# First raw-Bass version of the fused two-layer block (masked attention with projection and layer norms, then adjacency product with linear and layer norm), software-pipelined over batch elements on five engines

A Trainium2 kernel in raw Bass, reviewed for correctness before it was run.

## The reference

~~~python
import numpy as np
import jax
import jax.numpy as jnp
def _softmax(x, axis=-1):
    return jax.nn.softmax(x, axis=axis)
def _gelu(x):
    return jax.nn.gelu(x, approximate=True)
def _silu(x):
    return jax.nn.silu(x)
def _sigmoid(x):
    return jax.nn.sigmoid(x)
def _layernorm(x, axis=-1, eps=1e-05):
    m = jnp.mean(x, axis=axis, keepdims=True)
    v = jnp.var(x, axis=axis, keepdims=True)
    return (x - m) / jnp.sqrt(v + eps)
def _scatter_add(tgt, idx, src, axis=0):
    return tgt.at[idx].add(src)
def _segment_sum(src, seg, n):
    return jax.ops.segment_sum(src, seg, n)
kernel_name = 'mk_adj_resnorm_d2_adj_r2_de4f29'
def setup_inputs(seed: int=0):
    np.random.seed(seed)
    _w = jnp.asarray
    def _rec_inputs():
        import jax
        import jax.numpy as jnp
        _gk = jax.random.key(seed)
        x = 7.34e-05 + 1 * jax.random.normal(jax.random.fold_in(_gk, 1), (64, 128, 256), jnp.float32)
        _a = jax.random.bernoulli(jax.random.fold_in(_gk, 2), 0.015625, (128, 128))
        _a = jnp.logical_or(_a, jnp.swapaxes(_a, -1, -2))
        _a = jnp.logical_or(_a, jnp.eye(128, dtype=bool))
        _af = _a.astype(jnp.float32)
        adj = _af
        return (x, adj)
    x, adj = _rec_inputs()
    def _L0_gnn_setup():
        import jax, jax.numpy as jnp
        import numpy as np
        B, N, D, H = (16, 1025, 256, 8)
        LN_EPS = 1e-05
        def _make_mask(key, n):
            n_proto = n - 1
            adj = jax.random.bernoulli(key, 0.03, (n_proto, n_proto)).astype(jnp.float32)
            adj = jnp.clip(adj + adj.T + jnp.eye(n_proto, dtype=jnp.float32), 0.0, 1.0)
            mask = jnp.zeros((n, n), dtype=jnp.float32)
            mask = mask.at[0, :].set(1.0).at[:, 0].set(1.0)
            mask = mask.at[1:, 1:].set(adj)
            return mask
        key = jax.random.key(seed)
        ks = jax.random.split(key, 7)
        s = 1.0 / np.sqrt(D)
        return {'x': jax.random.normal(ks[0], (B, N, D), dtype=jnp.float32), 'w_qkv': jax.random.uniform(ks[1], (D, 3 * D), dtype=jnp.float32, minval=-s, maxval=s), 'w_proj': jax.random.uniform(ks[2], (D, D), dtype=jnp.float32, minval=-s, maxval=s), 'b_proj': jnp.zeros((D,), dtype=jnp.float32), 'ln_gamma': jnp.ones((D,), dtype=jnp.float32), 'ln_beta': jnp.zeros((D,), dtype=jnp.float32), 'attn_mask': _make_mask(ks[3], N)}
    _L0_gnn_all = _L0_gnn_setup()
    _L0_gnn_in = {k: v for k, v in _L0_gnn_all.items() if k in ('w_qkv', 'w_proj', 'b_proj', 'ln_gamma', 'ln_beta')}
    del _L0_gnn_all
    def _L1_gnn_setup():
        import jax, jax.numpy as jnp
        import numpy as np
        B, N, D, O = (8, 2048, 256, 256)
        key = jax.random.key(seed)
        k1, k2, k3, k4 = jax.random.split(key, 4)
        x = jax.random.normal(k1, (B, N, D), dtype=jnp.float32)
        adj = jax.random.uniform(k2, (N, N), dtype=jnp.float32)
        weight = jax.random.normal(k3, (D, O), dtype=jnp.float32) * 0.02
        bias = jax.random.normal(k4, (O,), dtype=jnp.float32) * 0.02
        return {'x': x, 'adj': adj, 'weight': weight, 'bias': bias}
    _L1_gnn_all = _L1_gnn_setup()
    _L1_gnn_in = {k: v for k, v in _L1_gnn_all.items() if k in ('weight', 'bias')}
    del _L1_gnn_all
    return {'x': x, 'adj': adj, 'L0_gnn_w_qkv': _L0_gnn_in['w_qkv'], 'L0_gnn_w_proj': _L0_gnn_in['w_proj'], 'L0_gnn_b_proj': _L0_gnn_in['b_proj'], 'L0_gnn_ln_gamma': _L0_gnn_in['ln_gamma'], 'L0_gnn_ln_beta': _L0_gnn_in['ln_beta'], 'L1_gnn_weight': _L1_gnn_in['weight'], 'L1_gnn_bias': _L1_gnn_in['bias']}
def reference(x, adj, L0_gnn_w_qkv, L0_gnn_w_proj, L0_gnn_b_proj, L0_gnn_ln_gamma, L0_gnn_ln_beta, L1_gnn_weight, L1_gnn_bias):
    import jax
    import jax.numpy as jnp
    def _L0_gnn_ref(x, w_qkv, w_proj, b_proj, ln_gamma, ln_beta, attn_mask):
        import jax, jax.numpy as jnp
        import numpy as np
        B, N, D, H = (16, 1025, 256, 8)
        LN_EPS = 1e-05
        def _make_mask(key, n):
            n_proto = n - 1
            adj = jax.random.bernoulli(key, 0.03, (n_proto, n_proto)).astype(jnp.float32)
            adj = jnp.clip(adj + adj.T + jnp.eye(n_proto, dtype=jnp.float32), 0.0, 1.0)
            mask = jnp.zeros((n, n), dtype=jnp.float32)
            mask = mask.at[0, :].set(1.0).at[:, 0].set(1.0)
            mask = mask.at[1:, 1:].set(adj)
            return mask
        b, n, d = x.shape
        hd = d // H
        scale = hd ** (-0.5)
        qkv = (x @ w_qkv).reshape(b, n, 3, H, hd).transpose(2, 0, 3, 1, 4)
        q, k, v = (qkv[0], qkv[1], qkv[2])
        attn = jnp.einsum('bhnd,bhmd->bhnm', q, k) * scale
        attn = jnp.where(attn_mask[None, None] == 0, -jnp.inf, attn)
        attn = jax.nn.softmax(attn, axis=-1)
        o = jnp.einsum('bhnm,bhmd->bhnd', attn, v).transpose(0, 2, 1, 3).reshape(b, n, d)
        o = o @ w_proj + b_proj
        mu = jnp.mean(o, axis=-1, keepdims=True)
        var = jnp.mean(jnp.square(o - mu), axis=-1, keepdims=True)
        ln = (o - mu) * jax.lax.rsqrt(var + LN_EPS) * ln_gamma + ln_beta
        return o + ln
    def _L1_gnn_ref(x, adj, weight, bias):
        import jax, jax.numpy as jnp
        import numpy as np
        B, N, D, O = (8, 2048, 256, 256)
        y = jnp.einsum('nm,bmd->bnd', adj, x)
        out = jnp.einsum('bnd,do->bno', y, weight) + bias
        return out
    x = _layernorm(x + _L0_gnn_ref(x, L0_gnn_w_qkv, L0_gnn_w_proj, L0_gnn_b_proj, L0_gnn_ln_gamma, L0_gnn_ln_beta, adj), axis=-1)
    x = _layernorm(x + _L1_gnn_ref(x, adj, L1_gnn_weight, L1_gnn_bias), axis=-1)
    return x
_drawn_inputs = setup_inputs
def setup_inputs(seed=0):
    import zlib
    import numpy as np
    out = dict(_drawn_inputs(seed))
    spreads = {'L0_gnn_b_proj': (0.0, 0.1), 'L0_gnn_ln_gamma': (1.0, 0.2), 'L0_gnn_ln_beta': (0.0, 0.1)}
    factors = {'L1_gnn_bias': 4.446}
    for name, (base, spread) in spreads.items():
        noise = np.random.default_rng([zlib.crc32(name.encode()), seed]).standard_normal(out[name].shape)
        drawn = base * np.exp(spread * noise) if base else spread * noise
        out[name] = jnp.asarray(drawn.astype(out[name].dtype))
    for name, factor in factors.items():
        out[name] = (out[name] * factor).astype(out[name].dtype)
    return out
~~~

## The kernel

A first version; none has passed the check yet.

The kernel computes both graph layers for all 64 batch elements in one pass, with every weight and mask resident in SBUF and all ordering done by hand-placed semaphores. Elements move through a slot pipeline. Projections run once per pair, four heads share one 512-column score matmul through a block-diagonal K, and later slots finish the projection, the norms and the adjacency product. A register loop covers the steady pairs, with unrolled slots before and after it. QKV precision comes from a high/low float32r split with three product terms, and the mask is an additive 1e30 on negated scores, so a running minimum gives the softmax shift.

~~~python
import concourse.bass as bass
from concourse import mybir
from contextlib import ExitStack
F32 = mybir.dt.float32
F32R = mybir.dt.float32r
ALU = mybir.AluOpType
ACT = mybir.ActivationFunctionType
def gnn_block_kernel(nc, x, adj, w_qkv, w_proj, b_proj, gamma, beta, w_gnn, b_gnn, out):
    B, N, D = x.shape
    HD = 32
    H = D // HD
    KC = D // 128
    HC = H // KC
    PAIRS = B // 2
    SCALE = float(HD) ** -0.5
    EPS = 1e-5
    BLOCKED = 1e30
    HUGE = 3e38
    ctx = ExitStack()
    with ctx:
        def sb(name, shape, dt=F32):
            return ctx.enter_context(nc.sbuf_tensor(name, shape, dt))
        def bank(name):
            return ctx.enter_context(nc.psum_tensor(name, [128, 512], F32))
        def sem(name):
            return ctx.enter_context(nc.semaphore(name))
        wqkv = sb("wqkv", [128, KC, 3 * D])
        wqkv_hi = sb("wqkv_hi", [128, KC, 3 * D], F32R)
        wqkv_lo = sb("wqkv_lo", [128, KC, 3 * D], F32R)
        wproj = sb("wproj", [128, KC, D])
        wgnn = sb("wgnn", [128, KC, D])
        gamma_b = sb("gamma_b", [128, D])
        beta_b = sb("beta_b", [128, D])
        bias_rows = sb("bias_rows", [128, 2, D])
        bias_hi = sb("bias_hi", [128, 2, D], F32R)
        bias_lo = sb("bias_lo", [128, 2, D])
        bias_parts = sb("bias_parts", [128, 2, D], F32R)
        ones_f = sb("ones_f", [128, 128])
        ones_r = sb("ones_r", [128, 128], F32R)
        ident = sb("ident", [128, 128])
        adj_sb = sb("adj_sb", [128, N])
        adj_t = sb("adj_t", [128, N])
        block_add = sb("block_add", [128, N])
        minus_half = sb("minus_half", [128, 1])
        x_in = sb("x_in", [128, 2, D])
        xt_hi = sb("xt_hi", [128, KC, 2, N], F32R)
        xt_lo = sb("xt_lo", [128, KC, 2, N], F32R)
        q_t = sb("q_t", [128, KC, 2, N])
        k_t = sb("k_t", [128, KC, 2, N])
        k_diag = sb("k_diag", [128, KC, 2, HC, N])
        v_sb = sb("v_sb", [128, 2, D])
        x_plus_beta = sb("x_plus_beta", [128, B, D])
        probs = sb("probs", [128, 2, KC, HC, N])
        neg_max = sb("neg_max", [128, 2, H])
        row_sum = sb("row_sum", [128, 2, H])
        row_inv = sb("row_inv", [128, 2, H])
        probs_t = sb("probs_t", [128, 2, KC, HC, N])
        o_t = sb("o_t", [128, 2, KC, N])
        o_gamma = sb("o_gamma", [128, 2, D])
        o_plus_x = sb("o_plus_x", [128, 2, D])
        t_sb = sb("t_sb", [128, 2, D])
        x1 = sb("x1", [128, 2, D])
        y_t = sb("y_t", [128, 2, KC, N])
        u_sb = sb("u_sb", [128, 2, D])
        out_sb = sb("out_sb", [128, 2, D])
        o_raw, t_raw, u_raw = (sb(n, [128, 2, 6]) for n in ("o_raw", "t_raw", "u_raw"))
        o_mv, t_mv, u_mv = (sb(n, [128, 2, 2]) for n in ("o_mv", "t_mv", "u_mv"))
        o_ve, t_ve, u_ve = (sb(n, [128, 2, 1]) for n in ("o_ve", "t_ve", "u_ve"))
        o_rstd, t_rstd, u_rstd = (sb(n, [128, 2, 1]) for n in ("o_rstd", "t_rstd", "u_rstd"))
        scores = [bank("scores0"), bank("scores1")]
        trans = [bank("trans0"), bank("trans1")]
        kv_bank, qx_bank = bank("kv_bank"), bank("qx_bank")
        oy_bank, pw_bank = bank("oy_bank"), bank("pw_bank")
        x_loaded, k_diag_in, out_stored = sem("x_loaded"), sem("k_diag_in"), sem("out_stored")
        wqkv_in, adj_in, bias_in, beta_in = sem("wqkv_in"), sem("adj_in"), sem("bias_in"), sem("beta_in")
        gamma_in, wproj_in, wgnn_in = sem("gamma_in"), sem("wproj_in"), sem("wgnn_in")
        bias_zero, ident_zero, ident_made, kdiag_zero = (
            sem("bias_zero"), sem("ident_zero"), sem("ident_made"), sem("kdiag_zero"))
        half_made, hi_made, lo_made, bias_step = sem("half_made"), sem("hi_made"), sem("lo_made"), sem("bias_step")
        bias_made, ones_set, ones_made = sem("bias_made"), sem("ones_set"), sem("ones_made")
        adjt_done, adjt_made, mask_made = sem("adjt_done"), sem("adjt_made"), sem("mask_made")
        xt_done, xt_hi_made, xt_lo_made = sem("xt_done"), sem("xt_hi_made"), sem("xt_lo_made")
        k_done, k_made, q_done, q_made = sem("k_done"), sem("k_made"), sem("q_done"), sem("q_made")
        v_done, v_made, x_added = sem("v_done"), sem("v_made"), sem("x_added")
        s_done = [sem("s_done0"), sem("s_done1")]
        masked = [sem("masked0"), sem("masked1")]
        exp_done = [sem("exp_done0"), sem("exp_done1")]
        inv_made = [sem("inv_made0"), sem("inv_made1")]
        normed = [sem("normed0"), sem("normed1")]
        pt_done = [sem("pt_done0"), sem("pt_done1")]
        pt_made = [sem("pt_made0"), sem("pt_made1")]
        pv_done, ot_made, proj_done = sem("pv_done"), sem("ot_made"), sem("proj_done")
        o_stats, o_moments, o_scaled, o_summed = sem("o_stats"), sem("o_moments"), sem("o_scaled"), sem("o_summed")
        o_eps, o_rstd_made = sem("o_eps"), sem("o_rstd_made")
        t_made, t_stats, t_moments, t_eps, t_rstd_made = (
            sem("t_made"), sem("t_stats"), sem("t_moments"), sem("t_eps"), sem("t_rstd_made"))
        x1_made, y_done, yt_made, w_done = sem("x1_made"), sem("y_done"), sem("yt_made"), sem("w_done")
        u_made, u_stats, u_moments, u_eps, u_rstd_made = (
            sem("u_made"), sem("u_stats"), sem("u_moments"), sem("u_eps"), sem("u_rstd_made"))
        out_made = sem("out_made")
        def pair_slots(eng, slot):
            FIRST, LAST = 3, PAIRS - 2
            for q in range(-1, FIRST):
                slot(q, 0, False)
                slot(q, 1, False)
            with eng.Fori(FIRST, LAST) as q:
                slot(q, 0, True)
                slot(q, 1, True)
            for q in range(LAST, PAIRS + 2):
                slot(q, 0, False)
                slot(q, 1, False)
        def real(b, steady):
            return steady or 0 <= b < B
        def real_pair(q, steady):
            return steady or 0 <= q < PAIRS
        block = ctx.enter_context(nc.Block())
        @block.sync
        def _(sp):
            sp.dma_start(x_in[:], x[0:2].rearrange("b n d -> n b d")).then_inc(x_loaded, 16)
            sp.dma_start(wqkv[:], w_qkv.rearrange("(c p) e -> p c e", p=128)).then_inc(wqkv_in, 16)
            sp.dma_start(adj_sb[:], adj).then_inc(adj_in, 16)
            sp.wait_ge(bias_zero, 1)
            for n, b in enumerate((b_proj, b_gnn)):
                sp.dma_start(bias_rows[0:2, n, :], b.partition_broadcast(2)).then_inc(bias_in, 16)
            sp.dma_start(beta_b[:], beta.partition_broadcast(128)).then_inc(beta_in, 16)
            sp.dma_start(gamma_b[:], gamma.partition_broadcast(128)).then_inc(gamma_in, 16)
            sp.dma_start(wproj[:], w_proj.rearrange("(c p) e -> p c e", p=128)).then_inc(wproj_in, 16)
            sp.dma_start(wgnn[:], w_gnn.rearrange("(c p) e -> p c e", p=128)).then_inc(wgnn_in, 16)
            def slot(q, par, steady):
                t = 2 * q + par
                if real(t - 4, steady):
                    sp.wait_ge(out_made, t - 3)
                    sp.dma_start(out[bass.ds(t - 4, 1)].rearrange("b n d -> n (b d)"),
                                 out_sb[:, par]).then_inc(out_stored, 16)
                if par == 0 and real_pair(q + 2, steady):
                    sp.wait_ge(xt_done, q + 2)
                    sp.wait_ge(x_added, q + 2)
                    sp.dma_start(x_in[:], x[bass.ds(2 * q + 4, 2)].rearrange("b n d -> n b d")).then_inc(x_loaded, 16)
                if par == 1 and real_pair(q + 1, steady):
                    sp.wait_ge(kdiag_zero, 1)
                    sp.wait_ge(k_made, q + 2)
                    if steady or q >= 0:
                        sp.wait_ge(s_done[1], t + 1)
                    for g in range(HC):
                        rows = slice(32 * g, 32 * g + 32)
                        sp.dma_start(k_diag[rows, :, :, g, :].rearrange("p c b m -> p (c b) m"),
                                     k_t[rows].rearrange("p c b m -> p (c b) m")).then_inc(k_diag_in, 16)
            pair_slots(sp, slot)
            sp.wait_ge(out_stored, 16 * B)
        @block.gpsimd
        def _(pool):
            nc.gpsimd.memset(bias_rows[:], 0.0).then_inc(bias_zero, 1)
            nc.gpsimd.memset(ident[:], 0.0).then_inc(ident_zero, 1)
            pool.wait_ge(ident_zero, 1)
            nc.gpsimd.affine_select(out=ident[:], in_=ident[:], compare_op=ALU.not_equal, fill=1.0, base=0,
                                    pattern=[[-1, 128]], channel_multiplier=1).then_inc(ident_made, 1)
            nc.gpsimd.memset(k_diag[:], 0.0).then_inc(kdiag_zero, 1)
            nc.gpsimd.memset(minus_half[:], -0.5).then_inc(half_made, 1)
            pool.wait_ge(half_made, 1)
            pool.wait_ge(beta_in, 16)
            def rstd(moments, count, par, mv, with_eps, eps_made, dest, made):
                pool.wait_ge(half_made, 1)
                pool.wait_ge(moments, count)
                nc.gpsimd.tensor_scalar(with_eps[:, par], mv[:, par, 1:2], EPS, None, ALU.add).then_inc(eps_made, 1)
                pool.wait_ge(eps_made, count)
                nc.gpsimd.tensor_tensor(dest[:, par], with_eps[:, par], minus_half[:], ALU.pow).then_inc(made, 1)
            def normalise(t, par, c):
                pool.wait_ge(inv_made[c], t + 1)
                p = probs[:, par, c]
                nc.gpsimd.tensor_tensor(
                    p, p, row_inv[:, par, HC * c:HC * c + HC, None].to_broadcast([128, HC, N]),
                    ALU.mult).then_inc(normed[c], 1)
            def slot(q, par, steady):
                t = 2 * q + par
                if real(t - 2, steady):
                    rstd(o_moments, t - 1, par, o_mv, o_ve, o_eps, o_rstd, o_rstd_made)
                if par == 0 and real_pair(q + 1, steady):
                    pool.wait_ge(x_loaded, 16 * (q + 2))
                    nc.gpsimd.tensor_tensor(
                        x_plus_beta[:, bass.ds(2 * q + 2, 2)], x_in[:],
                        beta_b[:, None, :].to_broadcast([128, 2, D]), ALU.add).then_inc(x_added, 1)
                if real(t - 2, steady):
                    rstd(t_moments, t - 1, par, t_mv, t_ve, t_eps, t_rstd, t_rstd_made)
                if real(t, steady):
                    normalise(t, par, 0)
                if real(t - 3, steady):
                    rstd(u_moments, t - 2, 1 - par, u_mv, u_ve, u_eps, u_rstd, u_rstd_made)
                if real(t, steady):
                    normalise(t, par, 1)
            pair_slots(pool, slot)
        @block.scalar
        def _(act):
            act.wait_ge(wqkv_in, 16)
            nc.scalar.activation(wqkv_hi[:], wqkv[:], ACT.Copy).then_inc(hi_made, 1)
            act.wait_ge(adjt_done, 1)
            nc.scalar.activation(adj_t[:], trans[0][:, 0:N], ACT.Copy).then_inc(adjt_made, 1)
            def slot(q, par, steady):
                t = 2 * q + par
                if real(t - 3, steady):
                    act.wait_ge(y_done, t - 2)
                    nc.scalar.activation(y_t[:, 1 - par], oy_bank[:, 0:D].rearrange("p (c n) -> p c n", c=KC),
                                         ACT.Copy).then_inc(yt_made, 1)
                if real(t - 1, steady):
                    for c in range(KC):
                        act.wait_ge(pt_done[c], t)
                        nc.scalar.activation(probs_t[:, 1 - par, c], trans[c][:].rearrange("p (j n) -> p j n", j=HC),
                                             ACT.Copy).then_inc(pt_made[c], 1)
                for c in range(KC):
                    if real(t, steady):
                        act.wait_ge(masked[c], t + 1)
                        if steady or t >= 2:
                            act.wait_ge(pt_done[c], t - 1)
                        for j in range(HC):
                            h = HC * c + j
                            last = nc.scalar.activation(
                                probs[:, par, c, j], scores[c][:, j * N:j * N + N], ACT.Exp,
                                bias=neg_max[:, par, h:h + 1], scale=-1.0, accum_out=row_sum[:, par, h:h + 1])
                        last.then_inc(exp_done[c], 1)
                    if c == 0 and par == 1 and real_pair(q + 1, steady):
                        act.wait_ge(k_done, q + 2)
                        if steady or q >= 0:
                            act.wait_ge(k_diag_in, 16 * HC * (q + 1))
                        nc.scalar.activation(k_t[:], kv_bank[:].rearrange("p (c b m) -> p c b m", c=KC, b=2),
                                             ACT.Copy).then_inc(k_made, 1)
                if real(t - 1, steady):
                    act.wait_ge(pv_done, t)
                    nc.scalar.activation(o_t[:, 1 - par], oy_bank[:, 0:D].rearrange("p (c n) -> p c n", c=KC),
                                         ACT.Copy).then_inc(ot_made, 1)
                if par == 1 and real_pair(q + 1, steady):
                    act.wait_ge(q_done, q + 2)
                    nc.scalar.activation(q_t[:], qx_bank[:].rearrange("p (c b n) -> p c b n", c=KC, b=2),
                                         ACT.Copy, scale=-SCALE).then_inc(q_made, 1)
                if par == 0 and real_pair(q, steady):
                    act.wait_ge(v_done, q + 1)
                    nc.scalar.activation(v_sb[:], kv_bank[:].rearrange("p (b d) -> p b d", b=2),
                                         ACT.Copy).then_inc(v_made, 1)
                if par == 0 and real_pair(q + 1, steady):
                    act.wait_ge(xt_done, q + 2)
                    nc.scalar.activation(xt_hi[:], qx_bank[:].rearrange("p (c b n) -> p c b n", c=KC, b=2),
                                         ACT.Copy).then_inc(xt_hi_made, 1)
            pair_slots(act, slot)
        @block.vector
        def _(dve):
            nc.vector.memset(ones_f[:], 1.0).then_inc(ones_set, 1)
            dve.wait_ge(ones_set, 1)
            nc.vector.tensor_copy(ones_r[:], ones_f[:]).then_inc(ones_made, 1)
            dve.wait_ge(hi_made, 1)
            nc.vector.tensor_tensor(wqkv_lo[:], wqkv[:], wqkv_hi[:].bitcast(F32), ALU.subtract).then_inc(lo_made, 1)
            dve.wait_ge(bias_in, 32)
            nc.vector.tensor_copy(bias_hi[:], bias_rows[:]).then_inc(bias_step, 1)
            dve.wait_ge(bias_step, 1)
            nc.vector.tensor_tensor(bias_lo[:], bias_rows[:], bias_hi[:].bitcast(F32), ALU.subtract).then_inc(bias_step, 1)
            dve.wait_ge(bias_step, 2)
            dve.wait_ge(ident_made, 1)
            nc.vector.tensor_scalar(bias_lo[:], bias_lo[:], ident[:, 1:2], None, ALU.mult).then_inc(bias_step, 1)
            dve.wait_ge(bias_step, 3)
            for n in range(2):
                last = nc.vector.scalar_tensor_tensor(bias_parts[:, n], bias_hi[:, n].bitcast(F32), ident[:, 0:1],
                                                      bias_lo[:, n], ALU.mult, ALU.add)
            last.then_inc(bias_made, 1)
            dve.wait_ge(adj_in, 16)
            nc.vector.tensor_scalar(block_add[:], adj_sb[:], 0.0, BLOCKED, ALU.is_equal, ALU.mult).then_inc(mask_made, 1)
            dve.wait_ge(gamma_in, 16)
            def slot(q, par, steady):
                t = 2 * q + par
                if real(t - 4, steady):
                    dve.wait_ge(u_rstd_made, t - 3)
                    if steady or t - 4 >= 2:
                        dve.wait_ge(out_stored, 16 * (t - 5))
                    nc.vector.tensor_scalar(out_sb[:, par], u_sb[:, par], u_mv[:, par, 0:1], u_rstd[:, par],
                                            ALU.subtract, ALU.mult).then_inc(out_made, 1)
                if real(t - 2, steady):
                    o = pw_bank[:, 0:D]
                    dve.wait_ge(proj_done, t - 1)
                    nc.vector.bn_stats(o_raw[:, par], o).then_inc(o_stats, 1)
                    dve.wait_ge(mask_made, 1)
                    dve.wait_ge(o_stats, t - 1)
                    nc.vector.bn_aggr(o_mv[:, par], o_raw[:, par]).then_inc(o_moments, 1)
                    dve.wait_ge(x_added, q)
                    nc.vector.tensor_tensor(o_plus_x[:, par], o, x_plus_beta[:, bass.ds(t - 2, 1)].rearrange(
                        "p b d -> p (b d)"), ALU.add).then_inc(o_summed, 1)
                    dve.wait_ge(o_moments, t - 1)
                    nc.vector.scalar_tensor_tensor(o_gamma[:, par], o, o_mv[:, par, 0:1], gamma_b[:],
                                                   ALU.subtract, ALU.mult).then_inc(o_scaled, 1)
                if real(t, steady):
                    for c in range(KC):
                        dve.wait_ge(mask_made, 1)
                        dve.wait_ge(s_done[c], t + 1)
                        for j in range(HC):
                            s, h = scores[c][:, j * N:j * N + N], HC * c + j
                            last = nc.vector.tensor_tensor_reduce(
                                out=s, in0=s, in1=block_add[:], scale=1.0, scalar=HUGE, op0=ALU.add, op1=ALU.min,
                                accum_out=neg_max[:, par, h:h + 1])
                        last.then_inc(masked[c], 1)
                if real(t - 2, steady):
                    dve.wait_ge(o_rstd_made, t - 1)
                    dve.wait_ge(o_scaled, t - 1)
                    dve.wait_ge(o_summed, t - 1)
                    nc.vector.scalar_tensor_tensor(t_sb[:, par], o_gamma[:, par], o_rstd[:, par], o_plus_x[:, par],
                                                   ALU.mult, ALU.add).then_inc(t_made, 1)
                    dve.wait_ge(t_made, t - 1)
                    nc.vector.bn_stats(t_raw[:, par], t_sb[:, par]).then_inc(t_stats, 1)
                    dve.wait_ge(mask_made, 1)
                    dve.wait_ge(t_stats, t - 1)
                    nc.vector.bn_aggr(t_mv[:, par], t_raw[:, par]).then_inc(t_moments, 1)
                if real(t, steady):
                    dve.wait_ge(exp_done[0], t + 1)
                    nc.vector.reciprocal(row_inv[:, par, 0:HC], row_sum[:, par, 0:HC]).then_inc(inv_made[0], 1)
                if real(t - 3, steady):
                    dve.wait_ge(w_done, t - 2)
                    dve.wait_ge(x1_made, t - 2)
                    nc.vector.tensor_tensor(u_sb[:, 1 - par], pw_bank[:, 0:D], x1[:, 1 - par], ALU.add).then_inc(u_made, 1)
                    dve.wait_ge(u_made, t - 2)
                    nc.vector.bn_stats(u_raw[:, 1 - par], u_sb[:, 1 - par]).then_inc(u_stats, 1)
                    dve.wait_ge(mask_made, 1)
                    dve.wait_ge(u_stats, t - 2)
                    nc.vector.bn_aggr(u_mv[:, 1 - par], u_raw[:, 1 - par]).then_inc(u_moments, 1)
                if real(t - 2, steady):
                    dve.wait_ge(t_rstd_made, t - 1)
                    nc.vector.tensor_scalar(x1[:, par], t_sb[:, par], t_mv[:, par, 0:1], t_rstd[:, par],
                                            ALU.subtract, ALU.mult).then_inc(x1_made, 1)
                if real(t, steady):
                    dve.wait_ge(exp_done[1], t + 1)
                    nc.vector.reciprocal(row_inv[:, par, HC:H], row_sum[:, par, HC:H]).then_inc(inv_made[1], 1)
                if par == 0 and real_pair(q + 1, steady):
                    dve.wait_ge(xt_hi_made, q + 2)
                    nc.vector.tensor_tensor(xt_lo[:], qx_bank[:].rearrange("p (c b n) -> p c b n", c=KC, b=2),
                                            xt_hi[:].bitcast(F32), ALU.subtract).then_inc(xt_lo_made, 1)
            pair_slots(dve, slot)
        @block.tensor
        def _(pe):
            pe.wait_ge(ident_made, 1)
            pe.wait_ge(adj_in, 16)
            nc.tensor.transpose(trans[0][:, 0:N], adj_sb[:], ident[:]).then_inc(adjt_done, 1)
            def product(dest, parts_l, parts_r):
                terms = [(i, j, c) for i, j in ((0, 0), (0, 1), (1, 0)) for c in range(KC)]
                for n, (i, j, c) in enumerate(terms):
                    last = nc.tensor.matmul(dest, parts_l[i](c), parts_r[j](c), start=n == 0, stop=n == len(terms) - 1)
                return last
            def q_or_k(dest, first_col):
                for m in range(KC):
                    cols = slice(first_col + 128 * m, first_col + 128 * m + 128)
                    last = product(dest[:, 2 * N * m:2 * N * m + 2 * N],
                                   [lambda c, w=w, cols=cols: w[:, c, cols] for w in (wqkv_hi, wqkv_lo)],
                                   [lambda c, xt=xt: xt[:, c].rearrange("p b n -> p (b n)") for xt in (xt_hi, xt_lo)])
                return last
            def slot(q, par, steady):
                t = 2 * q + par
                if real(t, steady):
                    pe.wait_ge(k_diag_in, 16 * HC * (q + 1))
                    pe.wait_ge(q_made, q + 1)
                    for c in range(KC):
                        if steady or t >= 1:
                            pe.wait_ge(exp_done[c], t)
                        nc.tensor.matmul(scores[c][:], q_t[:, c, par], k_diag[:, c, par].rearrange("p j m -> p (j m)"),
                                         start=True, stop=True).then_inc(s_done[c], 1)
                if real(t - 3, steady):
                    pe.wait_ge(x1_made, t - 2)
                    if steady or real(t - 2, False):
                        pe.wait_ge(ot_made, t - 1)
                    for c in range(KC):
                        last = nc.tensor.matmul(oy_bank[:, c * N:c * N + N], x1[:, 1 - par, 128 * c:128 * c + 128],
                                                adj_t[:], start=True, stop=True)
                    last.then_inc(y_done, 1)
                if real(t - 1, steady):
                    for c in range(KC):
                        pe.wait_ge(normed[c], t)
                        if steady or t >= 2:
                            pe.wait_ge(pt_made[c], t - 1)
                        for j in range(HC):
                            last = nc.tensor.transpose(trans[c][:, j * N:j * N + N], probs[:, 1 - par, c, j], ident[:])
                        last.then_inc(pt_done[c], 1)
                if par == 1 and real_pair(q + 1, steady):
                    pe.wait_ge(xt_hi_made, q + 2)
                    pe.wait_ge(xt_lo_made, q + 2)
                    if steady or q >= 0:
                        pe.wait_ge(v_made, q + 1)
                    q_or_k(kv_bank, D).then_inc(k_done, 1)
                if real(t - 3, steady):
                    pe.wait_ge(yt_made, t - 2)
                    if steady or real(t - 2, False):
                        pe.wait_ge(o_scaled, t - 1)
                    nc.tensor.matmul(pw_bank[:, 0:D], ones_r[:], bias_parts[:, 1], start=True, stop=False)
                    for c in range(KC):
                        last = nc.tensor.matmul(pw_bank[:, 0:D], y_t[:, 1 - par, c], wgnn[:, c],
                                                start=False, stop=c == KC - 1)
                    last.then_inc(w_done, 1)
                if real(t - 1, steady):
                    pe.wait_ge(v_made, q + par)
                    if steady or real(t - 3, False):
                        pe.wait_ge(yt_made, t - 2)
                    for c in range(KC):
                        pe.wait_ge(pt_made[c], t)
                        for j in range(HC):
                            first = 32 * (HC * c + j)
                            last = nc.tensor.matmul(oy_bank[32 * j:32 * j + 32, c * N:c * N + N],
                                                    v_sb[:, 1 - par, first:first + 32], probs_t[:, 1 - par, c, j],
                                                    start=True, stop=True)
                    last.then_inc(pv_done, 1)
                if par == 1 and real_pair(q + 1, steady):
                    q_or_k(qx_bank, 0).then_inc(q_done, 1)
                if par == 0 and real_pair(q, steady):
                    pe.wait_ge(k_made, q + 1)
                    for b in range(2):
                        last = product(kv_bank[:, D * b:D * b + D],
                                       [lambda c, xt=xt, b=b: xt[:, c, b] for xt in (xt_hi, xt_lo)],
                                       [lambda c, w=w: w[:, c, 2 * D:3 * D] for w in (wqkv_hi, wqkv_lo)])
                    last.then_inc(v_done, 1)
                if real(t - 1, steady):
                    pe.wait_ge(ot_made, t)
                    if steady or real(t - 3, False):
                        pe.wait_ge(u_made, t - 2)
                    nc.tensor.matmul(pw_bank[:, 0:D], ones_r[:], bias_parts[:, 0], start=True, stop=False)
                    for c in range(KC):
                        last = nc.tensor.matmul(pw_bank[:, 0:D], o_t[:, 1 - par, c], wproj[:, c],
                                                start=False, stop=c == KC - 1)
                    last.then_inc(proj_done, 1)
                if par == 0 and real_pair(q + 1, steady):
                    pe.wait_ge(x_loaded, 16 * (q + 2))
                    if steady or q >= 0:
                        pe.wait_ge(q_made, q + 1)
                    for c in range(KC):
                        for b in range(2):
                            at = (2 * c + b) * N
                            last = nc.tensor.transpose(qx_bank[:, at:at + N], x_in[:, b, 128 * c:128 * c + 128], ident[:])
                    last.then_inc(xt_done, 1)
            pe.wait_ge(ones_made, 1)
            pe.wait_ge(bias_made, 1)
            pe.wait_ge(lo_made, 1)
            pe.wait_ge(adjt_made, 1)
            pe.wait_ge(wproj_in, 16)
            pe.wait_ge(wgnn_in, 16)
            pair_slots(pe, slot)
INPUTS = ["x", "adj", "L0_gnn_w_qkv", "L0_gnn_w_proj", "L0_gnn_b_proj", "L0_gnn_ln_gamma", "L0_gnn_ln_beta",
          "L1_gnn_weight", "L1_gnn_bias"]
def kernel(**inputs):
    import numpy as np
    import concourse.bacc as bacc
    from concourse.bass_utils import run_bass_kernel_spmd
    nc = bacc.Bacc("TRN2", target_bir_lowering=False, num_devices=1)
    arrays, args = {}, []
    for name in INPUTS:
        a = np.ascontiguousarray(inputs[name])
        arrays[f"in_{name}"] = a
        args.append(nc.dram_tensor(f"in_{name}", a.shape, mybir.dt.from_np(a.dtype), kind="ExternalInput").ap())
    args.append(nc.dram_tensor("result", inputs["x"].shape, F32, kind="ExternalOutput").ap())
    gnn_block_kernel(nc, *args)
    return run_bass_kernel_spmd(nc, [arrays], core_ids=[0]).results[0]["result"]
~~~

## The check

The check is the build for the chip, then a run in the instruction-level simulator with its race detector on. The run must end, and the outputs must be finite and agree with the reference within bounds. The ways it can end:

A. it passes
B. a data race: two accesses to the same memory (SBUF, PSUM or DRAM) that nothing orders, a PSUM bank conflict among them
C. a semaphore race: a wait that different increments can meet, or an increment or clear that is not ordered with a wait and can change what the wait sees
D. deadlock or hang: instructions wait on each other for ever, whether the build finds the cycle, the simulator stops, or the run times out
E. NaN or inf turns up in an output or on the way
F. wrong values: finite, but they differ from the reference by more than the check allows
G. a read of memory that was never written or still holds another tile's data, or an access out of bounds
H. the build refuses the kernel: no space, an operand or instruction that the hardware rules do not allow, or a check of the builder such as low-precision accumulation
I. the chip stops the program with an error

## The review, before the run

Notation: slot t = 2q + par.

**Space.** The SBUF tensors add up to about 151 KiB per partition, of which `x_plus_beta` takes 64 KiB. Eight PSUM tensors of 2 KiB fill the eight banks. About 72 semaphores are used.

**PSUM banks.**
- `scores[c]`: PE waits `exp_done[c]` >= t, DVE waits `s_done[c]`, and ACT waits `masked[c]`. Safe.
- `trans[c]`: guarded by `pt_made[c]` >= t-1. The first use, for adj, is covered by `adjt_made`.
- `kv_bank`: K(q+1) waits `v_made` and V(q) waits `k_made`. `qx_bank`: the transposes wait `q_made`; Q follows the waits on `xt_hi_made` and `xt_lo_made`.
- `oy_bank`: y waits `ot_made` t-1 and PV waits `yt_made` t-2.
- `pw_bank`: w waits `o_scaled` and proj waits `u_made`. Two edges skip these waits. At t=2, proj(1) has no `u_made` wait. However, `ot_made` 2 follows exp(2) on ACT, which needs `masked` 3, and DVE issues that after its reads of o(0). At t=66, w(63) skips `o_scaled`. However, `x1_made` 64 follows the u(62) read on DVE. Both are closed.
- Start flags: groups sharing a bank run one after another. The four PV heads of a chunk write separate quadrants, and each head is a single matmul with `start=True, stop=True`, so no partial sum is lost.

**SBUF reuse.**
- `probs`: exp(t) waits `pt_done[c]` t-1.
- `v_sb`: overwritten only after ACT has waited `pv_done` for the pair's second element.
- `k_t`: rewritten after `k_diag_in` reaches 64(q+1).
- `k_diag`: refilled after `s_done[1]` t+1.
- `x_in`: refilled after both `xt_done` and `x_added`.
- `x1`, `t_sb`, `o_mv` and `u_mv`: chains through DVE, Pool and PE close them. Same-engine read-after-write has explicit waits, such as `o_stats`, `t_made`, `u_made` and `o_eps`.

**DMA semaphore counts.** The Trainium skill's DMA page says completion is not FIFO per issuing engine, and that two DMAs in flight on one semaphore can together satisfy a threshold meant for the first. Each DMA semaphore therefore needs that test.
- `x_loaded`: one load in flight, because the next load waits for both consumers.
- `bias_in`: two DMAs, but only the full 32 is awaited.
- `k_diag_in`: four DMAs, but only multiples of 64 are awaited. The next four cannot start before `k_made` and `s_done[1]`.
- `out_stored`: SP issues each store after `sp.wait_ge(out_made, t - 3)` and does not wait for the previous store. DVE guards reuse of `out_sb[:, par]` with `dve.wait_ge(out_stored, 16 * (t - 5))`.

Take t=6. DVE wants store 0 complete and waits for 16. Store 1 was issued once `out_made` reached 2, in slot 5, and DVE made that increment with no `out_stored` wait. Stores 0 and 1 can both be in flight. Twelve increments from store 0 and four from store 1 also make 16, so the wait does not identify store 0. DVE may then overwrite `out_sb[:, 0]` while store 0 still reads it. The pattern repeats in every later slot. Timing probably hides it, since a slot is likely longer than a store, but nothing in the code orders the two stores. One semaphore per parity would remove the ambiguity. This is the place that deserves the least trust.

**Deadlock.** Walking PE, ACT, DVE, Pool and SP through slots -2 to 2, a steady slot and slots 64 to 67, every wait points to an earlier slot or to an earlier stage of the same slot. Loop bounds 3 to 29 keep pair q+2 at most 31 and t-4 at least 2.

**Layout and numerics.** Head rows 32g of chunk c land in `k_diag[..., g, :]`. PV puts head 4c+j on partitions 32j. `adj_t` is the transpose that y needs. Every row has a self-loop, so `neg_max` comes from an unmasked score, and masked exponentials become 0. The bias rows sum hi and lo through ones. All float32r operands are written as float32r.

**Build.** Pool `pow` in `tensor_tensor`, `tensor_tensor_reduce` writing PSUM in place, and register wait values are plausible but rest on the builder.

Chances: A 0.27, B 0.07, C 0.46, D 0.03, E 0.02, F 0.05, G 0.02, H 0.07, I 0.01.

Forecast: C

## The result

The version failed with a semaphore race.

~~~text
SemaphoreRace: DVE (I-1020) waits for semaphore $102 out_stored >= 16, which can be met by SP (I-92) (incremented it to 16) and also by SP (I-97) (incremented it to 32): on hardware the wait may pass after either.
~~~

## The repair

A later version passed the same check. Against the failing version:

~~~diff
--- before.py
+++ after.py
@@ -41,7 +41,7 @@
         adj_sb = sb("adj_sb", [128, N])
         adj_t = sb("adj_t", [128, N])
         block_add = sb("block_add", [128, N])
-        minus_half = sb("minus_half", [128, 1])
+        minus_half, eps_col = sb("minus_half", [128, 1]), sb("eps_col", [128, 1])
         x_in = sb("x_in", [128, 2, D])
         xt_hi = sb("xt_hi", [128, KC, 2, N], F32R)
         xt_lo = sb("xt_lo", [128, KC, 2, N], F32R)
@@ -71,7 +71,8 @@
         trans = [bank("trans0"), bank("trans1")]
         kv_bank, qx_bank = bank("kv_bank"), bank("qx_bank")
         oy_bank, pw_bank = bank("oy_bank"), bank("pw_bank")
-        x_loaded, k_diag_in, out_stored = sem("x_loaded"), sem("k_diag_in"), sem("out_stored")
+        x_loaded, k_diag_in = sem("x_loaded"), sem("k_diag_in")
+        out_stored = [sem("out_stored0"), sem("out_stored1")]
         wqkv_in, adj_in, bias_in, beta_in = sem("wqkv_in"), sem("adj_in"), sem("bias_in"), sem("beta_in")
         gamma_in, wproj_in, wgnn_in = sem("gamma_in"), sem("wproj_in"), sem("wgnn_in")
         bias_zero, ident_zero, ident_made, kdiag_zero = (
@@ -79,6 +80,7 @@
         half_made, hi_made, lo_made, bias_step = sem("half_made"), sem("hi_made"), sem("lo_made"), sem("bias_step")
         bias_made, ones_set, ones_made = sem("bias_made"), sem("ones_set"), sem("ones_made")
         adjt_done, adjt_made, mask_made = sem("adjt_done"), sem("adjt_made"), sem("mask_made")
+        mask_turn = sem("mask_turn")
         xt_done, xt_hi_made, xt_lo_made = sem("xt_done"), sem("xt_hi_made"), sem("xt_lo_made")
         k_done, k_made, q_done, q_made = sem("k_done"), sem("k_made"), sem("q_done"), sem("q_made")
         v_done, v_made, x_added = sem("v_done"), sem("v_made"), sem("x_added")
@@ -131,7 +133,7 @@
                 if real(t - 4, steady):
                     sp.wait_ge(out_made, t - 3)
                     sp.dma_start(out[bass.ds(t - 4, 1)].rearrange("b n d -> n (b d)"),
-                                 out_sb[:, par]).then_inc(out_stored, 16)
+                                 out_sb[:, par]).then_inc(out_stored[par], 16)
                 if par == 0 and real_pair(q + 2, steady):
                     sp.wait_ge(xt_done, q + 2)
                     sp.wait_ge(x_added, q + 2)
@@ -146,7 +148,8 @@
                         sp.dma_start(k_diag[rows, :, :, g, :].rearrange("p c b m -> p (c b) m"),
                                      k_t[rows].rearrange("p c b m -> p (c b) m")).then_inc(k_diag_in, 16)
             pair_slots(sp, slot)
-            sp.wait_ge(out_stored, 16 * B)
+            for par in range(2):
+                sp.wait_ge(out_stored[par], 16 * PAIRS)
         @block.gpsimd
         def _(pool):
             nc.gpsimd.memset(bias_rows[:], 0.0).then_inc(bias_zero, 1)
@@ -156,12 +159,12 @@
                                     pattern=[[-1, 128]], channel_multiplier=1).then_inc(ident_made, 1)
             nc.gpsimd.memset(k_diag[:], 0.0).then_inc(kdiag_zero, 1)
             nc.gpsimd.memset(minus_half[:], -0.5).then_inc(half_made, 1)
-            pool.wait_ge(half_made, 1)
+            nc.gpsimd.memset(eps_col[:], EPS).then_inc(half_made, 1)
+            pool.wait_ge(half_made, 2)
             pool.wait_ge(beta_in, 16)
             def rstd(moments, count, par, mv, with_eps, eps_made, dest, made):
-                pool.wait_ge(half_made, 1)
                 pool.wait_ge(moments, count)
-                nc.gpsimd.tensor_scalar(with_eps[:, par], mv[:, par, 1:2], EPS, None, ALU.add).then_inc(eps_made, 1)
+                nc.gpsimd.tensor_tensor(with_eps[:, par], mv[:, par, 1:2], eps_col[:], ALU.add).then_inc(eps_made, 1)
                 pool.wait_ge(eps_made, count)
                 nc.gpsimd.tensor_tensor(dest[:, par], with_eps[:, par], minus_half[:], ALU.pow).then_inc(made, 1)
             def normalise(t, par, c):
@@ -265,8 +268,8 @@
                 t = 2 * q + par
                 if real(t - 4, steady):
                     dve.wait_ge(u_rstd_made, t - 3)
-                    if steady or t - 4 >= 2:
-                        dve.wait_ge(out_stored, 16 * (t - 5))
+                    if steady or t - 6 >= 0:
+                        dve.wait_ge(out_stored[par], 16 * (q - 2))
                     nc.vector.tensor_scalar(out_sb[:, par], u_sb[:, par], u_mv[:, par, 0:1], u_rstd[:, par],
                                             ALU.subtract, ALU.mult).then_inc(out_made, 1)
                 if real(t - 2, steady):
@@ -284,8 +287,8 @@
                                                    ALU.subtract, ALU.mult).then_inc(o_scaled, 1)
                 if real(t, steady):
                     for c in range(KC):
-                        dve.wait_ge(mask_made, 1)
                         dve.wait_ge(s_done[c], t + 1)
+                        dve.sem_inc(mask_turn, 1)
                         for j in range(HC):
                             s, h = scores[c][:, j * N:j * N + N], HC * c + j
                             last = nc.vector.tensor_tensor_reduce(
~~~

## Which parts matter

Each of these was run through the same check:

- only the part of the repair at lines 44 to 44 (from `minus_half = sb("minus_half", [128, 1])`) of the failing version: failed with a semaphore race, as before
- the repair without its part at lines 159 to 164 (from `pool.wait_ge(half_made, 1)`) of the failing version: passed the check

## Why

The fault is one completion semaphore shared by all output stores, together with a wait that means "the older store of two".

SP issues one store per slot:

`sp.wait_ge(out_made, t - 3)`
`... out_sb[:, par]).then_inc(out_stored, 16)`

SP does not wait for the previous store. DVE protects reuse of the half of `out_sb` with:

`dve.wait_ge(out_stored, 16 * (t - 5))`

The guard `steady or t - 4 >= 2` makes t = 6 the first slot that reaches this wait, which is q = 3, par = 0, the first trip of the register loop. There the threshold is 16 * (6 - 5) = 16. DVE wants store 0 (issued by SP in slot 4) to be finished before it writes element 2 into `out_sb[:, 0]`.

Store 1 is issued in slot 5, once `out_made` reaches 2. DVE makes that second increment in its own slot 5, where t - 4 = 1 and the guard is false, so no wait on `out_stored` comes first. When DVE reaches the wait in slot 6, stores 0 and 1 may therefore both be in flight.

Both add 16 to the same semaphore, so completion of either can satisfy `>= 16`. That is the tool's message: the wait "can be met by SP (I-92) (incremented it to 16) and also by SP (I-97) (incremented it to 32)". The gap of five fits the code. After store 0 come two waits and the `x_in` load of slot 4, then one wait and store 1 in slot 5. By the same arithmetic, every later wait needs t - 5 stores while one more, store t - 5, may be running.

The repair gives each parity its own semaphore. The store increments `out_stored[par]`, and DVE waits `dve.wait_ge(out_stored[par], 16 * (q - 2))`. Element t - 4 = 2(q - 2) + par has exactly q - 2 predecessors of its parity, so the count is right.

The next store on that semaphore cannot be issued before this wait, because its `out_made` increment comes from the DVE instruction behind the wait. The one before the awaited store was already awaited two slots earlier. At most one store per semaphore is in flight, so the threshold names one DMA. This cures the fault instead of silencing the check. The new guard `t - 6 >= 0` equals the old one, and the final waits of `16 * PAIRS` on both semaphores cover all 64 stores.

The runs clear other lines. Declaring `eps_col` alone failed as before. The repair without the Pool change at lines 159 to 164 (the memset of `eps_col`, and `tensor_tensor` in place of `tensor_scalar`) passed, so that change is not needed.

The third change replaces `dve.wait_ge(mask_made, 1)` in the score loop with `dve.sem_inc(mask_turn, 1)`. It touches no store and no line of `out_stored`, and no printed line waits on `mask_turn`. By reading, it has nothing to do with the message: `mask_made` has one increment and a threshold of 1.

Neither the `out_stored` lines alone nor the repair without the mask lines is among the runs. So whether the check would have raised a second complaint without the mask lines is not settled (not run).

## On a chip

It can do harm on a chip: the Trainium skill's DMA page says that with two DMAs in flight on one semaphore, the later one's early engine completions can fill the count meant for the earlier, and reports stale data from this on trn2. Here DVE could overwrite `out_sb[:, par]` while an older store still reads it, so some rows of that output element would carry values of the element two later. Store t - 6 is issued in slot t - 2 and the overwrite comes in slot t, so the store would have to outlast about two slots; how often that happens was not run.

## The review in hindsight

The review forecast C and named the semaphore, the wait and the pair of stores. The deciding step was to ask of each DMA semaphore whether a second DMA could be in flight at the moment of the wait. It answered for `x_loaded`, `bias_in` and `k_diag_in` by the waits that precede the next DMA, or by the full count being awaited.

For `out_stored` it put in t = 6, found a threshold of 16, and saw that `out_made` could reach 2 in slot 5 with no wait on `out_stored` before it. The reported thresholds and increments match that trip. It also judged that timing would probably hide the overlap and still did not treat that as an ordering, which is what the checker's wording requires. The remedy it suggested, one semaphore per parity, is what the repair does. No real flaw in the review bears on the result.

## What to carry to other kernels

When a double-buffered store or load shares one DMA semaphore, take the first slot that waits, put the numbers in, and list every DMA that may have been issued by then. If more DMAs than the threshold counts may have been issued by then, and no wait orders the extra ones after the completion of the counted ones, the wait does not name the one it is meant for. Use one semaphore per buffer, recount the thresholds per buffer, and check that the next DMA on each semaphore cannot start before the wait on the last. Where several DMAs in flight together share one semaphore, check that only their full total is awaited and that no further one can start before that wait has passed or before its issuer has itself waited for that total.
